# A change to a kernel

A Trainium2 kernel in raw Bass. Each change is traced through the code before it is run; then its result is given, and at the end why.

## The inputs

From the reference program:

~~~python
kernel_name = 'mk_gnn_ffn_d1_gnn_r8_68f33d'
~~~

The reference program's inputs, by name, type and shape:

~~~text
x: float32 [6250, 256]
src: int32 [106250]
dst: int32 [106250]
edge_weight: float32 [106250]
L0_gnn_W: float32 [256, 256]
L0_gnn_a1: float32 [256, 1]
L0_gnn_a2: float32 [256, 1]
L0_ffn_W_fx: float32 [256, 512]
L0_ffn_b_fx: float32 [512]
L0_ffn_W_x: float32 [256, 512]
L0_ffn_b_x: float32 [512]
L0_ffn_W_slice: float32 [64, 64]
L0_ffn_b_slice: float32 [64]
L0_ffn_W_q: float32 [64, 64]
L0_ffn_W_k: float32 [64, 64]
L0_ffn_W_v: float32 [64, 64]
L0_ffn_W_out: float32 [512, 256]
L0_ffn_b_out: float32 [256]
L0_ffn_temperature: float32 [1, 8, 1, 1]
~~~

## The kernel

This version passes the check below. Parts that the changes do not touch are left out, as marked.

~~~python
import numpy as np
from contextlib import ExitStack
import concourse.bass as bass
from concourse import mybir
F32 = mybir.dt.float32
BF16 = mybir.dt.bfloat16
I32 = mybir.dt.int32
U8 = mybir.dt.uint8
ALU = mybir.AluOpType
ACT = mybir.ActivationFunctionType
AX = mybir.AxisListType
P = 128
N = 6250
F = 256
# ... lines 15 to 19 left out
EC = -(-(ECOL + 1) // 32) * 32
T1 = 6
PB1 = T1 * P + P
NT1 = NB * T1
TS = 12
TQ = TS + 1
T = NT1 + NB * TQ
OV = -(-(E // P + NB) // 2) * 2
PB = TQ * P + P
OFF = NB * PB1
LL = OFF + NB * PB + OV * P + (EC - ECOL) * P
SL = 18
RING = SL - 1
CH = 4
GC = 32
HC = GC // 2
RUN = 80
NG = EC // GC
HS = HC + 1
VB = 2 * NB
G1 = 8
STEPS = {2: range(0, 4), 3: range(4, 9), 4: range(9, 14), 5: range(14, 19), 6: range(19, 24), 7: range(24, 25)}
WG = 3
# ... lines 43 to 47 left out
GW = F + 1
# ... lines 49 to 56 left out
        self.eng, self.sem, self.n, self.loop, self.per = eng, sem, 0, 0, 0
# ... lines 58 to 67 left out
def build(nc, x, src, dst, ew, W, a1, a2, W_fx, b_fx, W_x, b_x, W_slice, b_slice, W_q, W_k, W_v,
          W_out, b_out, temp, out, gtab, srt, ovs):
    with ExitStack() as ctx:
        def sb(name, shape, dt=F32):
            return ctx.enter_context(nc.sbuf_tensor(name, shape, dt))
        def sem(name):
            return ctx.enter_context(nc.semaphore(name))
        bank = [ctx.enter_context(nc.psum_tensor(f"bank{i}", [P, 512], F32)) for i in range(8)]
# ... lines 76 to 78 left out
        accf = big[:, 0:NB * GW]
        srec = sb("srec", [P, 2, T])
        RW = max(SL * GW, 4736)
        SW = max(SL * P, 2308)
        rows_t = sb("rows", [P, RW])
        rows = rows_t[:, 0:SL * GW].rearrange("p (u w) -> p u w", w=GW)
        S_t = sb("S", [P, SW])
        S = S_t[:, 0:SL * P].rearrange("p (u r) -> p u r", r=P)
# ... lines 87 to 94 left out
        carve = Carve(big, NB * GW, 4 * NB * P)
# ... lines 96 to 101 left out
        rankf = carve(EC)
# ... lines 103 to 107 left out
        cnt, ntf, ctf, base = carve(NB), carve(NB), carve(NB), carve(NB)
# ... lines 109 to 131 left out
        ring1 = carve(NT1, I32)
        lof1 = carve(NT1)
        carve = Carve(big, 0, NB * GW)
# ... lines 135 to 145 left out
        vals2 = bank[4][:, 0:2 * GC].rearrange("p (v j) -> p v j", j=GC)
        rank2 = bank[4][:, 2 * GC:3 * GC]
# ... lines 148 to 165 left out
        orow = carve(GW)
        oS = carve(P)
        carve = Carve(S_t, 0, SW)
        Wg = carve(2 * GW).rearrange("p (k w) -> p k w", k=2)
        Gt = carve(2 * GW).rearrange("p (k w) -> p k w", k=2)
# ... lines 171 to 210 left out
        RI, ZD, ZA, EX, LG, LD, VA, LV, RS, NW, NM = range(11)
# ... lines 212 to 218 left out
        ring_i = sb("ring_i", [P, 2, CH * TQ], I32)
        loi = sb("loi", [P, CH * TQ], I32)
        pki = sb("pki", [P, CH * TQ], I32)
        lof = sb("lof", [P, 2, CH * TQ])
        ovr = sb("ovr", [P, 2, GW])
        ag = sb("ag", [P, GW])
# ... lines 225 to 262 left out
        s_base = sem("s_base")
        s_bs = sem("s_bs")
        s_cp = sem("s_cp")
        s_tot = sem("s_tot")
# ... lines 267 to 270 left out
        s_quad = sem("s_quad")
        s_hs = sem("s_hs")
        s_hv = sem("s_hv")
        s_put = sem("s_put")
# ... lines 275 to 313 left out
        s_idx = sem("s_idx")
        s_row = [sem(f"s_row{u}") for u in range(SL)]
        s_more = sem("s_more")
        s_evac = sem("s_evac")
        s_pd = [sem(f"s_pd{k}") for k in range(2)]
        s_list = [sem(f"s_list{k}") for k in range(2)]
# ... lines 320 to 326 stand in the diff
        s_w3z = sem("s_w3z")
        s_w3 = sem("s_w3")
        s_z1 = sem("s_z1")
        s_l1 = sem("s_l1")
        s_l2 = sem("s_l2")
        s_zs = sem("s_zs")
# ... lines 333 to 361 left out
        for i, w in enumerate((W_q, W_k, W_v)):
            late += [(W3[k * G:(k + 1) * G, i, k * G:(k + 1) * G], w) for k in range(2)]
        LAST = NB - 1
        def turn(n):
            return n % SL
        def turns(n):
            return n // SL + 1
        def before(n):
            return n - SL + 1
        def slot(b, u):
            return (b * TS + u) % RING if u < TS else SL - 1
# ... lines 373 to 379 stand in the diff
            n = b * TS + u - RING
# ... lines 381 to 387 stand in the diff
        SEEN = {t: NT1 + i + 1 for i, t in enumerate(built)}
        def blocks(p):
            return [b for b in (2 * p, 2 * p + 1) if b < NB]
        early = {g: (max(0, 16 * (g - G1 - 1)), max(0, 16 * (g - G1))) for g in range(G1, NG)}
        EARLY = early[NG - 1][1]
        LAG, SLAG = 9, 5
        def share(g, late):
# ... lines 395 to 400 stand in the diff
            sp.wait_ge(s_clear, 1)
            for t, a in ((rowi, src), (coli, dst), (ewf, ew)):
                sp.dma_start(t[:, 0:ECOL], a[0:P * ECOL].rearrange("(p j) -> p j", p=P)).then_inc(s_edge, 16)
                sp.dma_start(t[0:EREST, ECOL:ECOL + 1],
                             a[P * ECOL:E].rearrange("(p j) -> p j", j=1)).then_inc(s_edge, 16)
            sp.wait_ge(s_clear, 3)
# ... lines 407 to 421 left out
            def half(lo, hi, sem):
                for k in range(2):
                    d = srec[:, k, lo * T1:hi * T1].rearrange("p (b t) -> p b t", t=T1)
                    a = srt[k * LL + lo * PB1:k * LL + hi * PB1, :].rearrange("(b q) o -> b (q o)", q=PB1)
                    sp.dma_start(d, a[:, 0:T1 * P].rearrange("b (p t) -> p b t", t=T1)).then_inc(sem, 16)
            sp.wait_ge(s_run, 32 * G1)
# ... lines 428 to 431 left out
            sp.wait_ge(s_run, 32 * NG)
# ... lines 433 to 439 left out
            def lists(lo, hi, sem):
                for k in range(2):
                    d = srec[:, k, NT1 + lo * TQ:NT1 + hi * TQ].rearrange("p (b t) -> p b t", t=TQ)
                    a = srt[k * LL + OFF + lo * PB:k * LL + OFF + hi * PB, :].rearrange("(b q) o -> b (q o)", q=PB)
                    sp.dma_start(d[:, :, 0:TS], a[:, 0:TS * P].rearrange("b (p t) -> p b t", t=TS)).then_inc(sem, 16)
                    sp.dma_start(d[:, :, TS:TQ], a[:, TS * P:TQ * P].rearrange("b (p t) -> p b t", t=1),
# ... lines 446 to 485 left out
        def _(pool):
            pool.iota(iota[:, :], pattern=[[1, P]], base=0, channel_multiplier=0,
                      allow_small_or_imprecise_dtypes=True).then_inc(s_const, 1)
            pool.iota(iotap[:, :], pattern=[[1, 1]], base=0, channel_multiplier=1,
                      allow_small_or_imprecise_dtypes=True).then_inc(s_const, 1)
            pool.iota(slotf[:, ECOL:EC], pattern=[[P, EC - ECOL]], base=OFF + NB * PB + OV * P, channel_multiplier=1,
                      allow_small_or_imprecise_dtypes=True).then_inc(s_const, 1)
            for t, o, w in ((firstc, 0, PB1), (firstd, OFF, PB)):
                pool.iota(t[0:VB, :], pattern=[[1, 1]], base=o, channel_multiplier=w,
# ... lines 495 to 497 left out
            def send(g, h):
                k = g % 2
                if g == 0 and h == 0:
                    pool.wait_ge(s_zdma, 32)
                else:
                    pool.wait_ge(s_run, g * 32 + h * 16)
                pool.wait_ge(s_idx0, g + (1 + h))
                pool.wait_ge(s_out, g + 1)
                pool.sem_inc(s_tick, 1)
# ... lines 507 to 519 stand in the diff
                        bass.IndirectOffsetOnAxis(ap=ring1[:, n:n + 1], axis=0)).then_inc(s_row[turn(n)], 16)
            for g in range(G1):
                for h in range(2):
# ... lines 523 to 540 stand in the diff
                for n, t in enumerate((packf, ewf)):
                    if n == 1 or not start:
                        pool.wait_ge(s_scat[k], i * 32 * U + n * 16 * U)
                    if n == 1:
                        pool.sem_inc(s_tick, 1)
                        pool.tensor_scalar(ring_s[:, k, :], ring_s[:, k, :], LL, None, ALU.add)
# ... lines 547 to 563 left out
            with pool.If_ne(slow, 0):
# ... lines 565 to 567 left out
                pool.iota(iota_t, pattern=[[1, OV]], base=0, channel_multiplier=0,
# ... lines 569 to 576 left out
            def gather(b):
                if b % CH == 0:
                    pool.wait_ge(s_idx, 3 + b // CH)
                needed = pool.to_reg(pool.value_load(neededi[0:1, 0, b:b + 1], min_val=0, max_val=1))
                def tile(u, sem):
                    n = (b % CH) * TQ + u
                    pool.indirect_dma_start(
                        rows[:, slot(b, u), :], None, gtab[:, :],
# ... lines 585 to 594 stand in the diff
            for b in range(NB):
                gather(b)
        @block.vector
        def _(dve):
            step = Chain(dve, s_dve)
# ... lines 600 to 616 left out
            v.tensor_copy(buckets.rearrange("p b h j -> p b (h j)"), iotab[:, 0:NB].unsqueeze(2).broadcast_to([P, NB, GC]))
# ... lines 618 to 627 left out
            step(v.tensor_scalar(tmpi, rowi, P - 1, None, ALU.bitwise_and))
            step(v.tensor_copy(hif, sloti))
            step(v.tensor_copy(hib, sloti))
            step(v.scalar_tensor_tensor(tmpi, coli, 7, tmpi, ALU.logical_shift_left, ALU.bitwise_or))
            v.tensor_copy(packf, tmpi).then_inc(s_pack, 1)
# ... lines 633 to 639 stand in the diff
                                     buckets, ALU.is_equal))
                v.tensor_tensor(folded[k], flags4[k][:, :, :, 1:HC // 2 + 1], flags4[k][:, :, :, HC // 2 + 1:HS],
                                ALU.add).then_inc(s_flag, 1)
# ... lines 643 to 649 stand in the diff
                                        flags4[k][:, :, h, 1:HS].rearrange("p b j -> p j b"),
                                        w.unsqueeze(2).broadcast_to([P, HC, NB]), ALU.mult)
                m.then_inc(s_hv, 1)
            def ranks(g):
                k = g % 2
                dve.wait_ge(s_bs, g + 1)
                if g <= G1 + 1:
                    step(v.tensor_tensor_scan(run, reset, flags[k], 0.0, ALU.mult, ALU.add))
                else:
                    for lo in range(0, 2 * NB, 25):
                        n = min(25, 2 * NB - lo) * HS
                        m = v.tensor_tensor_scan(run[:, lo * HS:lo * HS + n], reset2[:, 0:n], flags[k][:, lo * HS:lo * HS + n],
                                                 0.0, ALU.mult, ALU.add)
                    step(m)
# ... lines 664 to 693 stand in the diff
                if g == G1 - 1:
                    v.tensor_scalar(part[0:VB, 5:6], bank[2][0:VB, 0:1], float(T1 * P), None, ALU.is_gt)
                    v.tensor_copy(idx[:, 1 - k, 0:1], firstd[0:VB, :]).then_inc(s_idx0, 1)
                else:
                    v.tensor_scalar(idx[:, 1 - k, 0:1], bank[2][0:VB, 0:1], float(most), at[0:VB, :],
                                    ALU.min, ALU.add).then_inc(s_idx0, 1)
            def gate(p):
# ... lines 701 to 708 left out
                v.reciprocal(Gt[:, 0:n, F:GW], sm[:, 0:n, 1:2]).then_inc(s_gr, n)
            def steps(g, lo, hi):
                for p in list(STEPS.get(g, ()))[lo:hi]:
                    gate(p)
            flag(0)
            flag(1)
            ranks(0)
            counts(0)
            for h in range(2):
                values(0, h)
            quad(0)
            for h in range(2):
                hot(0, h)
            flag(2)
            dve.wait_ge(s_w, 16 * len(wloads))
            for k in range(2):
                step(v.tensor_tensor_reduce(xn1[:, k, :], Wg[:, k, 0:F], a2b, 1.0, 0.0, ALU.mult, ALU.add,
                                            accum_out=Wg[:, k, F:GW]))
# ... lines 727 to 737 left out
            def bias():
                step(v.tensor_tensor(bxr.rearrange("p (h g) -> p h g", g=G), bxr.rearrange("p (h g) -> p h g", g=G),
                                     tb[0:3, :].unsqueeze(2).broadcast_to([3, H, G]), ALU.mult))
                step(v.tensor_copy(bxh, bxr))
                step(v.tensor_tensor(bxr, bxr, bxh, ALU.subtract))
                step(v.tensor_copy(bxm, bxr))
                step(v.tensor_tensor(bxr, bxr, bxm, ALU.subtract))
                step(v.tensor_scalar(bxf, bxh, pick[:, 0:1], None, ALU.mult))
                step(v.scalar_tensor_tensor(bxf, bxm, pick[:, 1:2], bxf, ALU.mult, ALU.add))
                v.scalar_tensor_tensor(P3[:, :], bxr, pick[:, 2:3], bxf, ALU.mult, ALU.add).then_inc(s_p3, 1)
# ... lines 748 to 769 left out
            place(0)
            ranks(1)
            counts(1)
            for h in range(2):
                values(1, h)
            quad(1)
            for h in range(2):
                hot(1, h)
            def decode(r, low, ring, rows_, n):
                step(v.tensor_copy(r, rows_))
                step(v.tensor_scalar(n, r, P - 1, None, ALU.bitwise_and))
                v.tensor_copy(low, n)
                v.tensor_scalar(ring, r, 7, None, ALU.logical_shift_right).then_inc(s_idx, 1)
            def decode1(lo, hi, i):
# ... lines 784 to 827 stand in the diff
            step(v.tensor_scalar(part[:, 1:2], part[:, 0:1], float(RUN), None, ALU.is_gt))
            step(v.tensor_scalar(part[0:VB, 2:3], bank[2][0:VB, 0:1], float(TQ * P), None, ALU.is_gt))
            step(v.tensor_tensor(part[0:VB, 1:2], part[0:VB, 1:2], part[0:VB, 2:3], ALU.max))
            v.tensor_tensor(part[0:VB, 1:2], part[0:VB, 1:2], part[0:VB, 5:6], ALU.max)
            step(v.memset(part[:, 4:5], 0.0))
            v.tensor_scalar(part[0:NB, 4:5], bank[2][0:NB, 0:1], float(TS * P), None, ALU.is_gt).then_inc(s_long, 1)
# ... lines 834 to 839 left out
            step(v.tensor_tensor_scan(sumf, ones[0:1, 0:NB], neededf, 0.0, ALU.mult, ALU.add))
            v.tensor_scalar(neededi[:, 1, :], sumf, 16.0, None, ALU.mult).then_inc(s_need, 1)
            dve.wait_ge(s_slow, 1)
            slow = dve.to_reg(dve.value_load(slowi[0:1, 0:1], min_val=0, max_val=1))
            select1(range(EARLY + 6, NT1))
# ... lines 845 to 851 stand in the diff
                gstep(v.memset(slotf[:, 0:ECOL], 0.0))
                with dve.Fori(0, NB // Q) as i:
                    gstep.enter(i, 0, Q + 1)
                    for q in range(Q):
                        gstep(v.tensor_scalar(scan, hif, iota[:, ds(i * Q + q, 1)], 0.0, ALU.is_equal, ALU.add,
# ... lines 857 to 861 left out
                gstep(v.tensor_scalar(limit[:, :], first[:, :], float(TQ * P), None, ALU.add))
                dve.wait_ge(s_pre, 1)
                gstep(v.tensor_scalar(ntf[:, :], bank[0][:, 64:64 + NB], float(-TQ * P), 0.0, ALU.add, ALU.max))
# ... lines 865 to 871 left out
                gstep(v.tensor_tensor(base[:, :], first[:, :], bank[0][:, 0:NB], ALU.add))
                gstep(v.tensor_scalar(base[:, :], base[:, :], -1.0, None, ALU.add))
                v.tensor_scalar(novi[:, :], ctf[0:1, NB - 1:NB], 1.0, None, ALU.max).then_inc(s_nov, 1)
                dve.wait_ge(s_nov, 1)
                with dve.Fori(0, NB) as b:
                    gstep.enter(b, 0, 6)
                    gstep(v.tensor_scalar(mask[:, :], hif, iota[:, ds(b, 1)], None, ALU.is_equal))
                    gstep(v.tensor_tensor_scan(scan, onesb[:, :], mask[:, :], base[:, ds(b, 1)], ALU.mult, ALU.add))
# ... lines 880 to 886 left out
            with dve.If_ne(slow, 0):
# ... lines 888 to 896 left out
                for c in range(2):
                    w = OV // 2
                    v.tensor_scalar(ge[0:1, c * w:(c + 1) * w], bank[1 + c][0:1, 0:w], float(LAST), float(GW),
# ... lines 900 to 905 left out
                with dve.Fori(0, nov) as t:
# ... lines 907 to 915 left out
                    off = dve.value_load(offi[0:1, ds(t, 1)], min_val=0, max_val=LAST * GW)
                    dve.wait_ge(s_oseg, t + 1)
                    v.tensor_tensor(accf[:, ds(off, GW)], accf[:, ds(off, GW)], bank[0][:, 0:GW], ALU.add).then_inc(s_oadd, 1)
# ... lines 919 to 921 left out
            def decode2(c):
                n = min(CH, NB - c * CH) * TQ
                lo = NT1 + c * CH * TQ
                decode(pki[:, 0:n], lof[:, c % 2, 0:n], ring_i[:, c % 2, 0:n], srec[:, 0, lo:lo + n], loi[:, 0:n])
                dve.wait_ge(s_idx, 3 + c)
# ... lines 927 to 940 stand in the diff
                if b == LAST:
                    step(v.tensor_tensor(ag[:, F:GW], ag[:, F:GW], padf[:, :], ALU.add))
            def heads(t):
                return t.rearrange("p (h g) -> p h g", g=G)
            def largest(b):
# ... lines 946 to 958 left out
            def gnn(b):
                step(v.reciprocal(col(RI), ag[:, F:GW]))
# ... lines 961 to 991 left out
            select(0, 0, TQ)
# ... lines 993 to 995 left out
            for b in range(NB):
# ... lines 997 to 1000 left out
                if b < LAST:
                    select(b + 1, 9, TQ)
# ... lines 1003 to 1029 left out
            def halves(dst, psum, last=None):
# ... lines 1031 to 1048 left out
            for lo in (0, G):
                m = v.tensor_tensor(ad[lo:lo + G, :, lo:lo + G], al[lo:lo + G, :, :],
                                    nrm[lo:lo + G, 2, :].unsqueeze(2).broadcast_to([G, NP2, G]), ALU.mult)
# ... lines 1052 to 1071 left out
        def _(act):
            a = nc.scalar
            a.preload_act_table_set("natural_log_exp_and_others")
            step = Chain(act, s_act)
            def guess(n, d, t, v):
                act.wait_ge(s_var, n)
                step(a.activation(t, v, ACT.Ln))
# ... lines 1079 to 1091 stand in the diff
            def xnorm(p):
                for k, b in enumerate(blocks(p)):
                    if p:
                        act.wait_ge(s_xt, b - 1)
                    a.activation(xn1[:, k, :], res[:, b, :], ACT.Identity,
                                 bias=nmr[:, b:b + 1], scale=rstd[:, b:b + 1]).then_inc(s_xn, 1)
            def xtrans(p):
                for k, b in enumerate(blocks(p)):
# ... lines 1100 to 1103 left out
            def gate(p):
                for k, b in enumerate(blocks(p)):
# ... lines 1106 to 1108 left out
                    a.activation(sm[:, k, 0:1], bank[3 + k][:, F:GW], ACT.Exp, scale=-1.0).then_inc(s_gx, 1)
            def gated(p):
                for k, b in enumerate(blocks(p)):
                    act.wait_ge(s_gr, b + 1)
                    a.activation(Gt[:, k, 0:F], bank[3 + k][:, 0:F], ACT.Identity, bias=zcol[:, 0:1],
                                 scale=Gt[:, k, F:GW]).then_inc(s_gt, 1)
            def evac(ns):
                for n in ns:
# ... lines 1117 to 1123 stand in the diff
                        act.wait_ge(s_evac, b + 1)
                        act.dma_start(ovs[:, b, :], ovr[:, k, :]).then_inc(s_pd[k], 16)
            front(0)
            front(1)
            for k in range(2):
                act.wait_ge(s_wxt, k + 1)
# ... lines 1130 to 1134 left out
            runs_out(0)
            front(2)
            guess(1, rstd[:, :], lnv[:, :], nwt[:, :])
            act.wait_ge(s_rs, 1)
            last = None
            for g in range(2, G1 + 1):
                todo = list(STEPS.get(g, ()))
                if todo and last is not None:
                    gate(last)
                for i, p in enumerate(todo):
                    if i and last is not None:
                        gate(last)
                    xnorm(p)
                    if i == 0:
                        front(g + 1)
                        runs_out(g - 1)
                    xtrans(p)
                    if last is not None:
                        gated(last)
                    last = p
                if not todo:
                    gate(last)
# ... lines 1157 to 1170 stand in the diff
                act.wait_ge(s_l1, b * 2 + 1)
                a.activation(col(LG), col(EX), ACT.Ln, bias=1.0).then_inc(s_l1, 1)
                if b:
                    act.wait_ge(s_x1, b)
                a.activation(pos[:, :], ag[:, 0:F], ACT.Relu, scale=col(RI)).then_inc(s_rel, 1)
                act.wait_ge(s_l2, b + 1)
# ... lines 1177 to 1185 left out
                a.activation(xn[:, b % 3, :], res[:, b, :], ACT.Identity,
                             bias=col(NM), scale=col(RS)).then_inc(s_xn, 1)
# ... lines 1188 to 1196 left out
            def keep(b):
# ... lines 1198 to 1202 left out
                for c in range(NP2):
                    m = a.activation(swt[:, c, b * P:b * P + n], bank[7][:, c * P:c * P + n], ACT.Identity, bias=zcol[:, 0:1],
# ... lines 1205 to 1217 left out
            for c in range(2, NP2):
                m = a.activation(Mn[:, c, :], bank[3][:, (c % 2) * F:(c % 2 + 1) * F], ACT.Identity, bias=zcol[:, 0:1],
# ... lines 1220 to 1237 left out
            load(1, 1, True)
            with act.Fori(1, NB // 2) as i:
                for k in range(2):
                    load(i * 2 + k, k, False)
            load(LAST, 0, False)
        @block.tensor
# ... lines 1244 to 1249 stand in the diff
                if g:
# ... lines 1251 to 1257 stand in the diff
                    pe.wait_ge(s_out, g - 1)
# ... lines 1259 to 1265 stand in the diff
                    pe.wait_ge(s_hs, g * 2 + h + 1)
                for j in range(lo, hi):
# ... lines 1268 to 1274 stand in the diff
            def total(g):
                k = g % 2
                fresh = g in (0, G1)
                pe.wait_ge(s_cp, g + 1)
                if g:
                    pe.wait_ge(s_idx0, g + 1)
# ... lines 1281 to 1287 stand in the diff
                    t = nc.tensor.transpose(ps[:, c * P:(c + 1) * P], src[:, c * P:(c + 1) * P], ident[:, :])
                t.then_inc(s_xt, 1)
            def xtrans(p):
                for k, b in enumerate(blocks(p)):
                    if p:
                        pe.wait_ge(s_xc, b - 1)
                    transposes(b, xn1[:, k, :], bank[6 + k])
            def support(p):
                for k, b in enumerate(blocks(p)):
                    pe.wait_ge(s_xc, b + 1)
                    if p:
# ... lines 1299 to 1312 stand in the diff
            pe.wait_ge(s_w, 16 * len(wloads))
            for k in range(2):
                for c in range(NP2):
                    t = nc.tensor.transpose(bank[6 + k][:, c * P:(c + 1) * P], Wxr[:, k, c // 2, (c % 2) * P:(c % 2 + 1) * P], ident[:, :])
                t.then_inc(s_wxt, 1)
            pe.wait_ge(s_wxc, 3)
            for c in range(NP2):
                for k in range(2):
                    mm(bank[4 + k][:, c * P:(c + 1) * P], WxT[:, c, k * P:(k + 1) * P], Ws2[:, :])
                m = mm(bank[3][0:3, c * P:(c + 1) * P], bxc3[:, c, :], Ws2[:, :])
            m.then_inc(s_wxs, 1)
            quads(0)
            total(0)
            put(0, 0)
            put(0, 1)
            above(2)
            pe.wait_ge(s_wxd, 1)
            quads(1)
            total(1)
            put(1, 0)
            put(1, 1)
            for g in range(2, G1):
# ... lines 1335 to 1341 left out
                above(g + 1)
                first(0)
                quads(g)
                total(g)
                second(0)
                put(g, 0, 0, HC // 2)
                first(1)
                put(g, 0, HC // 2, HC)
                second(1)
                put(g, 1, 0, HC // 2)
                first(2)
                put(g, 1, HC // 2, HC)
                second(2)
# ... lines 1355 to 1377 stand in the diff
                pe.wait_ge(s_cnt, 1)
                mm(bank[0][:, 0:NB], lower, cnt[:, :])
                mm(bank[0][:, 64:64 + NB], ones[:, :], cnt[:, :]).then_inc(s_pre, 1)
                pe.wait_ge(s_nov, 1)
                nov = pe.value_load(novi[0:1, 0:1], min_val=1, max_val=OV)
                mm(bank[0][0:NB, 128:129], ctf[0:1, :], ones[0:1, 0:1]).then_inc(s_ctc, 1)
                pe.wait_ge(s_ge, 2)
                for c in range(2):
                    w = OV // 2
                    m = mm(bank[1 + c][0:1, 0:w], ones[0:NB, 0:1], ge[0:NB, c * w:(c + 1) * w])
                m.then_inc(s_gs, 1)
                pe.wait_ge(s_off, 1)
                with pe.Fori(0, nov) as t:
# ... lines 1391 to 1393 left out
                    mm(bank[0][:, 0:GW], oS, orow).then_inc(s_oseg, 1)
            pe.wait_ge(s_zs, 1)
            pe.wait_ge(s_need, 1)
            pe.wait_ge(s_out, NG)
# ... lines 1398 to 1400 left out
            for c in (2, 3):
                mm(bank[c][:, :], zrow[0:1, 0:P], Wxs[0:1, 0, :], True, False)
            def segment(b, lo, hi):
                for u in range(lo, hi):
                    if u < TS:
                        pe.wait_ge(s_row[slot(b, u)], 16 * filled(b, u))
                    else:
                        pe.wait_ge(s_more, pe.value_load(neededi[0:1, 1, b:b + 1], min_val=16, max_val=16 * NB))
# ... lines 1409 to 1415 stand in the diff
                mm(bank[4][:, :], ones3[:, :], P3[:, :], True, False)
                pe.wait_ge(s_xc, b + NB + 1)
                mm(bank[4][:, :], xT[:, 0:P], Wxs[:, 0, :], False, False)
                mm(bank[4][:, :], xT[:, P:F], Wxs[:, 1, :], False, True).then_inc(s_lm, 1)
            def sums(b):
                w = lg[:, b % 2, :]
# ... lines 1422 to 1427 left out
                for c in range(NP2):
                    m = mm(bank[2 + c // 2][:, (c % 2) * F:(c % 2 + 1) * F], w[:, c * P:(c + 1) * P], xn[:, b % 3, :], False, False)
                m.then_inc(s_M, 1)
            segment(0, 0, TQ)
            for b in range(NB):
# ... lines 1433 to 1440 left out
                if b < LAST:
                    segment(b + 1, 9, TQ)
# ... lines 1443 to 1461 left out
            for c in range(NP2):
                o = bank[7][:, c * P:(c + 1) * P]
                cs = slice(c * P, (c + 1) * P)
                mm(o, Wfx[:, 0, cs], MnT[:, 0, cs], True, False)
                mm(o, Wfx[:, 1, cs], MnT[:, 1, cs], False, False)
                m = mm(o, bfx[:, cs], nbT[:, cs], False, True)
            m.then_inc(s_mid, 1)
            waitmic()
            for c in range(NP2):
                mm(bank[4][:, c * P:(c + 1) * P], W3[:, 0, :], tokd[:, c, :])
                mm(bank[5][:, c * G:(c + 1) * G], W3[:, 1, :], tokc[:, c, :])
                m = mm(bank[6][:, c * P:(c + 1) * P], tokd[:, c, :], W3[:, 2, :])
            m.then_inc(s_mid, 1)
            waitmic(1, 1)
            for c in range(NP2):
                m = mm(bank[7][:, c * G:(c + 1) * G], qd[:, c, :], kc[:, c, :])
# ... lines 1478 to 1483 left out
            for c in range(NP2):
                m = mm(bank[5][:, c * P:(c + 1) * P], vd[:, c, :], aT[:, c, :])
            m.then_inc(s_mid, 1)
            waitmic()
            for c in range(NP2):
                m = mm(bank[6 + c // 2][:, (c % 2) * F:(c % 2 + 1) * F], oT[:, c, :], Wo[:, c, :])
            m.then_inc(s_mid, 1)
            waitmic(1, 1)
            def product(b, k, first):
# ... lines 1493 to 1495 left out
                for c in range(NP2):
                    m = mm(bank[4 + k][:, 0:F], stg[:, k, c * P:(c + 1) * P], Pm[:, c, :], c == 0, c == NP2 - 1)
# ... lines 1498 to 1507 left out
def kernel(**inputs):
# ... lines 1509 to 1519 left out
    gtab = nc.dram_tensor("gated_rows_dram", (NB * P, GW), F32, kind="Internal").ap()
    srt = nc.dram_tensor("sorted_edges_dram", (2 * LL, 1), F32, kind="Internal").ap()
    ovs = nc.dram_tensor("overflow_sums_dram", (P, NB, GW), F32, kind="Internal").ap()
# ... lines 1523 to 1525 left out
~~~

## The check

Each version is built for the chip and then run in the instruction-level simulator with its race detector on. The run must end, and the outputs must be finite and agree with the reference within bounds. A version can fail by a data race, a semaphore race, a deadlock, NaN or inf, wrong values, a read of memory that it has not written, or a refusal by the build. The simulator fills memory that was never written with NaN and refuses most reads of bytes that still belong to an earlier tile.

## Change 1, to the kernel above

~~~diff
--- before.py
+++ after.py
@@ -320,7 +320,7 @@
         s_p3 = sem("s_p3")
         s_nacc = sem("s_nacc")
         s_S = sem("s_S")
-        s_seg = sem("s_seg")
+        s_mark = sem("s_mark")
         s_rel = sem("s_rel")
         s_ex = sem("s_ex")
         s_x1 = sem("s_x1")
@@ -373,7 +373,7 @@
         def filled(b, u):
             return (b * TS + u) // RING + 1 + (NT1 + SL - 1 - slot(b, u)) // SL
         def order(b, u):
-            return NT1 + b * TQ + u
+            return N1 + b * TQ + u
         def freed(b, u):
             if u == TS and b:
                 return order(b - 1, TS) + 1
@@ -381,7 +381,7 @@
             if u < TS and n >= 0:
                 return order(n // TS, n % TS) + 1
             s = slot(b, u)
-            return s + ((NT1 - 1 - s) // SL) * SL + 1
+            return MARK[s + ((NT1 - 1 - s) // SL) * SL]
         built = [(0, u) for u in range(TQ)] + [(1, u) for u in range(5)]
         for b in range(NB):
             built += [(b + 1, u) for u in range(5, TQ) if b + 1 < NB] + [(b + 2, u) for u in range(5) if b + 2 < NB]
@@ -395,6 +395,37 @@
             lo, hi = (max(0, n - late) for n in early[g])
             cuts = [lo + (hi - lo) * i // 4 for i in range(5)]
             return [range(cuts[i], cuts[i + 1]) for i in range(4)]
+        REST = [range(EARLY - LAG, EARLY - 4), range(EARLY - 4, EARLY + 1), range(EARLY + 1, EARLY + 6)]
+        REST += [range(n, min(n + 4, NT1)) for n in range(EARLY + 6, NT1, 4)]
+        GP = G1 + 1
+        MARK = {}
+        def mark(*names):
+            n = max(MARK.values(), default=0) + 1
+            for t in names:
+                MARK[t] = n
+        for g in range(GP, NG):
+            t = share(g, LAG)
+            mark(*t[0], ("tot", g))
+            if g > GP:
+                mark(("put", g - 1, 0))
+                mark(*t[1], ("put", g - 1, 1))
+            else:
+                mark(*t[1])
+            if g + 1 < NG:
+                mark(("base", g + 1))
+            mark(*t[2])
+            mark(*t[3])
+        mark(*REST[0], ("put", NG - 1, 0))
+        mark(*REST[1], ("put", NG - 1, 1))
+        for t in REST[2:]:
+            mark(*t)
+        N1 = max(MARK.values())
+        def total_at(g):
+            return (s_mark, MARK["tot", g]) if g >= GP else (s_tot, g + 1)
+        def put_at(g, h):
+            return (s_mark, MARK["put", g, h]) if g >= GP else (s_put, g * 2 + h + 1)
+        def base_at(g):
+            return (s_mark, MARK["base", g]) if g > GP else (s_base, g + 1)
         block = ctx.enter_context(nc.Block())
         @block.sync
         def _(sp):
@@ -507,13 +538,15 @@
                 pool.indirect_dma_start(
                     srt[:, :], bass.IndirectOffsetOnAxis(ap=idx[:, k, h:h + 1], axis=0),
                     runs[k][:, h * RUN:(h + 1) * RUN], None).then_inc(s_run, 16)
+            seen1 = [0]
             def fetch1(lo, hi):
                 for n in range(lo, hi):
                     if n == 0 or n == CH * T1:
                         pool.wait_ge(s_idx, 1 if n == 0 else 2)
                         pool.sem_inc(s_tick, 1)
-                    if n % WG == 0 and n >= SL:
-                        pool.wait_ge(s_seg, before(min(n + WG, NT1) - 1))
+                    if n >= SL and MARK[n - SL] > seen1[0]:
+                        seen1[0] = MARK[n - SL]
+                        pool.wait_ge(s_mark, seen1[0])
                         pool.sem_inc(s_tick, 1)
                     pool.indirect_dma_start(
                         rows[:, turn(n), :], None, gtab[:, :],
@@ -523,18 +556,31 @@
                     send(g, h)
             pool.wait_ge(s_gd[0], 16 * (NB // 2 + 1))
             pool.wait_ge(s_gd[1], 16 * (NB // 2))
-            for g in range(G1 + 1, NG):
+            for g in range(GP, NG):
                 lo, hi = early[g]
-                fetch1(lo, lo + 10)
-                send(g - 1, 0)
-                fetch1(lo + 10, lo + 14)
-                send(g - 1, 1)
-                fetch1(lo + 14, hi)
-            fetch1(EARLY, EARLY + 4)
+                if g == GP:
+                    fetch1(lo, lo + 10)
+                    send(g - 1, 0)
+                    fetch1(lo + 10, lo + 14)
+                    send(g - 1, 1)
+                    fetch1(lo + 14, hi)
+                elif g == GP + 1:
+                    fetch1(lo, hi)
+                else:
+                    fetch1(lo, lo + 4)
+                    send(g - 2, 0)
+                    fetch1(lo + 4, lo + 10)
+                    send(g - 2, 1)
+                    fetch1(lo + 10, hi)
+            fetch1(EARLY, EARLY + 3)
+            send(NG - 2, 0)
+            fetch1(EARLY + 3, EARLY + 6)
+            send(NG - 2, 1)
+            fetch1(EARLY + 6, EARLY + 14)
             send(NG - 1, 0)
-            fetch1(EARLY + 4, EARLY + 8)
+            fetch1(EARLY + 14, EARLY + 16)
             send(NG - 1, 1)
-            fetch1(EARLY + 8, NT1)
+            fetch1(EARLY + 16, NT1)
             pool.wait_ge(s_slow, 1)
             slow = pool.to_reg(pool.value_load(slowi[0:1, 0:1], min_val=0, max_val=1))
             def scatter(i, k, start=False):
@@ -585,10 +631,10 @@
                         bass.IndirectOffsetOnAxis(ap=ring_i[:, b // CH % 2, n:n + 1], axis=0)).then_inc(sem, 16)
                 for u in range(TS):
                     if u % WG == 0:
-                        pool.wait_ge(s_seg, max(freed(b, w) for w in range(u, u + WG)))
+                        pool.wait_ge(s_mark, max(freed(b, w) for w in range(u, u + WG)))
                         pool.sem_inc(s_tick, 1)
                     tile(u, s_row[slot(b, u)])
-                pool.wait_ge(s_seg, freed(b, TS))
+                pool.wait_ge(s_mark, freed(b, TS))
                 pool.sem_inc(s_tick, 1)
                 with pool.If_ne(needed, 0):
                     tile(TS, s_more)
@@ -633,7 +679,7 @@
             def flag(g):
                 k = g % 2
                 if g >= 2:
-                    dve.wait_ge(s_base, g - 1)
+                    dve.wait_ge(*base_at(g - 2))
                 step(v.tensor_tensor(flags4[k][:, :, :, 1:HS],
                                      hib[:, g * GC:(g + 1) * GC].rearrange("p (h j) -> p h j", h=2).unsqueeze(1)
                                      .broadcast_to([P, NB, 2, HC]),
@@ -643,7 +689,7 @@
             def values(g, h):
                 k = g % 2
                 if g:
-                    dve.wait_ge(s_put, g * 2 + h - 1)
+                    dve.wait_ge(*put_at(g - 1, h))
                 for i, t in enumerate((packf, ewf)):
                     w = vals2[:, i, h * HC:(h + 1) * HC] if g > G1 + 1 else t[:, g * GC + h * HC:g * GC + (h + 1) * HC]
                     m = v.tensor_tensor(hot_v[h][:, :, i, :],
@@ -664,30 +710,37 @@
             def counts(g):
                 k = g % 2
                 if g >= 2:
-                    dve.wait_ge(s_tot, g)
+                    dve.wait_ge(*total_at(g - 1))
                 for h in range(2):
                     m = v.tensor_tensor(cntp[k][:, h, :, :],
                                         run4[:, :, h, HC:HS].rearrange("p b o -> p o b").broadcast_to([P, 2, NB]),
                                         flags4[k][:, :, h, 0:1].rearrange("p b o -> p o b").broadcast_to([P, 2, NB]),
                                         ALU.subtract)
                 m.then_inc(s_cp, 1)
+                if g > GP:
+                    dve.wait_ge(*total_at(g - 1))
                 v.tensor_tensor(halved(prod, HC), run4[:, :, :, 1:HS], flags4[k][:, :, :, 1:HS], ALU.mult).then_inc(s_prod, 1)
             def quad(g):
                 at = rank2 if g > G1 + 1 else rankf[:, g * GC:(g + 1) * GC]
-                dve.wait_ge(s_quad, g + 1)
+                if g >= GP:
+                    dve.wait_ge(*total_at(g))
+                else:
+                    dve.wait_ge(s_quad, g + 1)
                 step(v.tensor_reduce(at, bank[1 + 4 * (g % 2)][:, F:F + P].rearrange("p (q j) -> p j q", j=GC), AX.X, ALU.add))
                 if g > G1 + 1:
-                    v.tensor_copy(rankf[:, g * GC:(g + 1) * GC], rank2)
+                    m = v.tensor_copy(rankf[:, g * GC:(g + 1) * GC], rank2)
+                    if g == NG - 1:
+                        step(m)
             def hot(g, h):
                 if g:
-                    dve.wait_ge(s_put, g * 2 + h - 1)
+                    dve.wait_ge(*put_at(g - 1, h))
                 r = rank2[:, h * HC:(h + 1) * HC] if g > G1 + 1 else rankf[:, g * GC + h * HC:g * GC + (h + 1) * HC]
                 v.tensor_tensor(hot_s[h], r.unsqueeze(2).broadcast_to([P, HC, RUN]),
                                 iota1[:, 0:RUN].unsqueeze(1).broadcast_to([P, HC, RUN]), ALU.is_equal).then_inc(s_hs, 1)
             def place(g):
                 k = g % 2
                 at, most = (firstc, T1 * P) if g < G1 else (firstd, TQ * P)
-                dve.wait_ge(s_tot, g + 1)
+                dve.wait_ge(*total_at(g))
                 if g:
                     dve.wait_ge(s_run, g * 32 - 16)
                 v.tensor_scalar(idx[:, k, 1:2], bank[2][0:VB, 1:2], float(most), at[0:VB, :], ALU.min, ALU.add)
@@ -784,44 +837,60 @@
                 dve.wait_ge(s_list[i], 32)
                 decode(tmpi[:, lo:hi], lof1[:, lo:hi], ring1[:, lo:hi], srec[:, 0, lo:hi], sloti[:, lo:hi])
                 dve.wait_ge(s_idx, i + 1)
+            seen1 = [0]
             def select1(ns):
                 for n in ns:
-                    if n >= SL:
-                        dve.wait_ge(s_seg, before(n))
+                    if n >= SL and MARK[n - SL] > seen1[0]:
+                        seen1[0] = MARK[n - SL]
+                        dve.wait_ge(s_mark, seen1[0])
                     v.tensor_scalar(S[:, turn(n), :], iota[:, :], lof1[:, n:n + 1], srec[:, 1, n:n + 1],
                                     ALU.is_equal, ALU.mult).then_inc(s_S, 1)
-            for g in range(2, NG):
-                tiles = share(g, SLAG) if g >= G1 else [()] * 4
-                if g == G1 + 1:
+            for g in range(2, GP):
+                ranks(g)
+                steps(g - 1, 2, 3)
+                counts(g)
+                flag(g + 1)
+                place(g - 1)
+                steps(g - 1, 3, 4)
+                values(g, 0)
+                steps(g - 1, 4, 5)
+                values(g, 1)
+                steps(g, 0, 1)
+                quad(g)
+                hot(g, 0)
+                steps(g, 1, 2)
+                hot(g, 1)
+                if g == 4:
+                    bias()
+            for g in range(GP, NG):
+                tiles = share(g, SLAG)
+                if g == GP:
                     for k in range(2):
                         dve.wait_ge(s_gd[k], 16 * len(range(k, NB, 2)))
                     decode1(0, CH * T1, 0)
                     step(v.tensor_copy(reset2, reset[:, 0:25 * HS]))
                 ranks(g)
-                steps(g - 1, 2, 3)
                 counts(g)
+                if g > GP:
+                    quad(g - 1)
+                    hot(g - 1, 0)
+                    hot(g - 1, 1)
                 if g + 1 < NG:
                     flag(g + 1)
                 place(g - 1)
-                steps(g - 1, 3, 4)
                 select1(tiles[0])
-                if g > G1 + 1:
+                select1(tiles[1])
+                if g > GP:
                     step(v.tensor_copy(vals2, packew.rearrange("p (v n) -> p v n", v=2)[:, :, g * GC:(g + 1) * GC]))
                 values(g, 0)
-                steps(g - 1, 4, 5)
-                select1(tiles[1])
+                select1(tiles[2])
                 values(g, 1)
-                steps(g, 0, 1)
-                quad(g)
-                hot(g, 0)
-                select1(tiles[2])
-                steps(g, 1, 2)
-                hot(g, 1)
-                if g == 4:
-                    bias()
-                if g == G1 + 1:
+                if g == GP:
                     decode1(CH * T1, NT1, 1)
                 select1(tiles[3])
+            quad(NG - 1)
+            hot(NG - 1, 0)
+            hot(NG - 1, 1)
             place(NG - 1)
             select1(range(EARLY - SLAG, EARLY + 6))
             step(v.tensor_reduce(part[:, 0:1], rankf, AX.X, ALU.max))
@@ -845,7 +914,7 @@
             with dve.If_ne(slow, 0):
                 gstep = Chain(dve, s_gen)
                 dve.wait_ge(s_run, 32 * NG)
-                dve.wait_ge(s_seg, NT1)
+                dve.wait_ge(s_mark, N1)
                 v.tensor_scalar(lower, iota[:, :], iotap[:, 0:1], None, ALU.is_gt)
                 v.memset(onesb, 1.0)
                 v.memset(accf, 0.0)
@@ -927,14 +996,14 @@
             def select(b, lo, hi):
                 for u in range(lo, hi):
                     n = (b % CH) * TQ + u
-                    dve.wait_ge(s_seg, freed(b, u))
+                    dve.wait_ge(s_mark, freed(b, u))
                     v.tensor_scalar(S[:, slot(b, u), :], iota[:, :], lof[:, b // CH % 2, n:n + 1],
                                     srec[:, 1, NT1 + b * TQ + u:NT1 + b * TQ + u + 1], ALU.is_equal, ALU.mult).then_inc(s_S, 1)
             def feat(b):
                 return res[:, ds(b, 1), :].rearrange("p o f -> p (o f)")
             def take(b):
                 k = b % 2
-                dve.wait_ge(s_seg, order(b, TS) + 1)
+                dve.wait_ge(s_mark, order(b, TS) + 1)
                 dve.wait_ge(s_ov[k], 16 * (b // 2 + 1))
                 v.tensor_tensor(ag[:, :], bank[k][:, 0:GW], ovr[:, k, :], ALU.add).then_inc(s_ev, 1)
                 dve.wait_ge(s_ev, b + 1)
@@ -1079,13 +1148,13 @@
                 a.activation(d, t, ACT.Exp, scale=-0.5).then_inc(s_rs0, 1)
             def front(g):
                 k = g % 2
-                act.wait_ge(s_base, g + 1)
+                act.wait_ge(*base_at(g))
                 if g >= 2:
                     act.wait_ge(s_cp, g - 1)
                 a.copy(flags4[k][:, :, :, 0], bank[0][:, 0:2 * NB].rearrange("p (b h) -> p b h", h=2)).then_inc(s_bs, 1)
             def runs_out(g):
                 k = g % 2
-                act.wait_ge(s_put, g * 2 + 2)
+                act.wait_ge(*put_at(g, 1))
                 if g >= 2:
                     act.wait_ge(s_run, g * 32 - 32)
                 a.copy(runs[k], bank[1 + 4 * k][0:VB, 0:2 * RUN]).then_inc(s_out, 1)
@@ -1117,7 +1186,7 @@
                     if n % T1 == T1 - 1:
                         b = n // T1
                         k = b % 2
-                        act.wait_ge(s_seg, n + 1)
+                        act.wait_ge(s_mark, MARK[n])
                         if b >= 2:
                             act.wait_ge(s_pd[k], 16 * (b // 2))
                         a.copy(ovr[:, k, :], bank[6 + k][:, 0:GW]).then_inc(s_evac, 1)
@@ -1157,14 +1226,23 @@
                     gated(last)
                     front(g + 1)
                     runs_out(g - 1)
-            for g in range(G1 + 1, NG):
-                runs_out(g - 1)
-                for i, ns in enumerate(share(g, LAG)):
-                    evac(ns)
-                    if i == 0 and g + 1 < NG:
-                        front(g + 1)
+            for g in range(GP, NG):
+                tiles = share(g, LAG)
+                if g == GP:
+                    runs_out(g - 1)
+                evac(tiles[0])
+                evac(tiles[1])
+                if g > GP:
+                    runs_out(g - 1)
+                if g + 1 < NG:
+                    front(g + 1)
+                evac(tiles[2])
+                evac(tiles[3])
+            evac(REST[0])
+            evac(REST[1])
             runs_out(NG - 1)
-            evac(range(EARLY - LAG, NT1))
+            for ns in REST[2:]:
+                evac(ns)
             def main(b):
                 act.wait_ge(s_z1, b + 1)
                 a.activation(col(EX), col(ZA), ACT.Exp).then_inc(s_l1, 1)
@@ -1244,6 +1322,11 @@
         def _(pe):
             def mm(o, l, r, start=True, stop=True):
                 return nc.tensor.matmul(o, l, r, start=start, stop=stop, skip_group_check=True)
+            def tell(m, own, *name):
+                if name in MARK:
+                    m.then_inc(s_mark, 1)
+                else:
+                    m.then_inc(own, 1)
             def above(g):
                 k = g % 2
                 pe.wait_ge(s_flag, g + 1)
@@ -1251,7 +1334,7 @@
                     pe.wait_ge(s_bs, g)
                 for j in range(HC // 2):
                     m = mm(bank[0][:, 0:VB], lowerb, folded[k][:, :, :, j], j == 0, j == HC // 2 - 1)
-                m.then_inc(s_base, 1)
+                tell(m, s_base, "base", g)
             def quads(g):
                 pe.wait_ge(s_prod, g + 1)
                 if g >= 2:
@@ -1259,7 +1342,8 @@
                 for n in range(0, NB * GC, P):
                     w = min(P, NB * GC - n)
                     m = mm(bank[1 + 4 * (g % 2)][:, F:F + w], identb, prod[:, n:n + w], n == 0, n + P >= NB * GC)
-                m.then_inc(s_quad, 1)
+                if g < GP:
+                    m.then_inc(s_quad, 1)
             def put(g, h, lo=0, hi=HC):
                 if lo == 0:
                     pe.wait_ge(s_hv, g * 2 + h + 1)
@@ -1268,7 +1352,7 @@
                     m = mm(bank[1 + 4 * (g % 2)][0:VB, h * RUN:(h + 1) * RUN], hot_v[h][:, j, :, :].rearrange("p v b -> p (v b)"),
                            hot_s[h][:, j, :], j == 0, j == HC - 1)
                 if hi == HC:
-                    m.then_inc(s_put, 1)
+                    tell(m, s_put, "put", g, h)
             def add(lo, hi, k, h, start=False):
                 return mm(bank[2][0:VB, lo:hi], cntp[k][:, h, :, :].rearrange("p v b -> p (v b)"),
                           oneb[:, lo:hi], start, False)
@@ -1281,7 +1365,7 @@
                 if not fresh:
                     add(1, 2, 1 - k, 1)
                 add(0, 2, k, 0, fresh)
-                add(0, 1, k, 1).then_inc(s_tot, 1)
+                tell(add(0, 1, k, 1), s_tot, "tot", g)
             def transposes(n, src, ps):
                 pe.wait_ge(s_xn, n + 1)
                 for c in range(2):
@@ -1299,14 +1383,16 @@
                         pe.wait_ge(s_gt, b - 1)
                     mm(bank[3 + k][:, 0:GW], xT1[:, k, 0:P], Wg[:, 0, :], True, False)
                     mm(bank[3 + k][:, 0:GW], xT1[:, k, P:F], Wg[:, 1, :], False, True).then_inc(s_gm, 1)
-            def segment1(ns):
+            def segment1(ns, last=True):
                 for n in ns:
                     b, u = divmod(n, T1)
                     pe.wait_ge(s_row[turn(n)], 16 * turns(n))
                     pe.wait_ge(s_S, n + 1)
                     if u == 0 and b >= 2:
                         pe.wait_ge(s_evac, b - 1)
-                    mm(bank[6 + b % 2][:, 0:GW], S[:, turn(n), :], rows[:, turn(n), :], u == 0, u == T1 - 1).then_inc(s_seg, 1)
+                    m = mm(bank[6 + b % 2][:, 0:GW], S[:, turn(n), :], rows[:, turn(n), :], u == 0, u == T1 - 1)
+                if last and len(ns):
+                    m.then_inc(s_mark, 1)
             pe.wait_ge(s_dve, 2)
             above(0)
             above(1)
@@ -1355,23 +1441,35 @@
                 for i in (3, 4):
                     first(i)
                     second(i)
-            for g in range(G1, NG):
+            quads(G1)
+            total(G1)
+            above(GP)
+            put(G1, 0)
+            put(G1, 1)
+            for g in range(GP, NG):
                 tiles = share(g, LAG)
-                segment1(tiles[0])
+                segment1(tiles[0], False)
                 quads(g)
                 total(g)
+                if g > GP:
+                    put(g - 1, 0)
+                segment1(tiles[1], g == GP)
+                if g > GP:
+                    put(g - 1, 1)
                 if g + 1 < NG:
                     above(g + 1)
-                segment1(tiles[1])
-                put(g, 0)
                 segment1(tiles[2])
-                put(g, 1)
                 segment1(tiles[3])
-            segment1(range(EARLY - LAG, EARLY + 6))
+            segment1(REST[0], False)
+            put(NG - 1, 0)
+            segment1(REST[1], False)
+            put(NG - 1, 1)
+            segment1(REST[2])
             pe.wait_ge(s_long, 1)
             nc.tensor.transpose(bank[0][0:1, 0:P], part[:, 1:2], ident[:, :])
             nc.tensor.transpose(bank[0][0:1, P:2 * P], part[:, 4:5], ident[:, :]).then_inc(s_longt, 1)
-            segment1(range(EARLY + 6, NT1))
+            for ns in REST[3:]:
+                segment1(ns)
             pe.wait_ge(s_slow, 1)
             slow = pe.to_reg(pe.value_load(slowi[0:1, 0:1], min_val=0, max_val=1))
             with pe.If_ne(slow, 0):
@@ -1409,7 +1507,7 @@
                     pe.wait_ge(s_S, SEEN[b, u])
                     if u == 0 and b >= 2:
                         pe.wait_ge(s_ev, b - 1)
-                    mm(bank[b % 2][:, 0:GW], S[:, slot(b, u), :], rows[:, slot(b, u), :], u == 0, u == TQ - 1).then_inc(s_seg, 1)
+                    mm(bank[b % 2][:, 0:GW], S[:, slot(b, u), :], rows[:, slot(b, u), :], u == 0, u == TQ - 1).then_inc(s_mark, 1)
             def logits(b):
                 if b:
                     pe.wait_ge(s_ls, b)
~~~

### Trace

1. Hunks in order.
- `s_seg` becomes `s_mark`.
- `order` is based on `N1`. `freed` falls back to `MARK[...]`.
- New `REST`, `GP`, `MARK`, `total_at`, `put_at`, `base_at`.
- Pool: `fetch1` waits on marks, and each `send` moves later (`g - 2`).
- `gather`, `select`, `take` and the slow path wait on `s_mark`.
- DVE: `flag`, `values`, `counts`, `quad`, `hot`, `place` change waits. `quad`/`hot` of g-1 move into iteration g.
- ACT: `front`, `runs_out`, `evac` change waits and order.
- PE: `tell`, fewer increments, and `put(g-1)` after `total(g)` (banks 0, 1, 2, 5, 6, 7).

2. Constants. N=6250 gives NB=49, NT1=294, GP=9. E is left out. The inputs have 106250 edges, so NG=26 and EARLY=272. The pattern repeats every g.

3. Do PE increments equal `MARK`?
- g=9: `share(9,9)` has cuts 0,1,3,5,7. The table gives {0,tot}=1, {1,2}=2, base10=3, {3,4}=4, {5,6}=5. PE: tile 0 silent, `total` +1, `segment1(tiles[1], g == GP)` +1, `above(10)` +1, +1, +1. Equal.
- g=10: cuts 7,11,15,19,23. Table: tot, put(9,0), t1 with put(9,1), base11, t2, t3, so six. PE emits the same six in the same order.
- g=25: no base, so five.
- Tail: `REST[0]`=263..267 with put(25,0), `REST[1]`=268..272 with put(25,1), `REST[2]`=273..277, then four groups of four to 293, so seven.
- N1 = 5+90+5+7 = 107 on both sides. Main segments add one per tile, matching `order(b,u)+1`.
- `above(9)` is not in `MARK`, so it is the tenth `s_base`, and `base_at(9)` asks for 10. `put(8,h)` uses `s_put` 17+h.

4. Is a mark on a later matmul valid for an earlier tile? The Trainium skill's TensorE page states that matmuls complete in program order and that one increment on the last is sound. `MARK` is monotone in n, so skipping a wait when `MARK[n - SL] <= seen1[0]` is covered. Only PE increments `s_mark`, so no different increment can meet a wait.

5. Could PE, ACT, DVE and Pool wait in a cycle? Take iteration g and count tiles from 16(g-10). PE tiles: t0 7..10, t1 11..14, t2 15..18, t3 19..22. DVE selects: 11..14, 15..18, 19..22, 23..26. Pool's section g: 16..31.
- `total(g)` needs `s_idx0` g+1, that is `place(g-1)`, which needs `s_run` (g-1)*32-16, that is `send(g-2,0)`. Pool gets there after relative tile 19, whose slot needs tile 1, in t2 of g-1. Its `s_out` g-1 is `runs_out(g-2)`, done in ACT iteration g-1. No dependence on `total(g)`.
- `send(g-2,1)` comes after relative tile 25, needing tile 7, marked by tot(g). Nothing before tot(g) needs it: `place(g-1)` asks only for the first half. Closed.
- `put(g-1,1)` follows t1, whose selects are `select1(tiles[0])`, before `values(g,0)`. Closed.
- DVE's last select, 26, needs tile 8, marked by tot(g). Fine.
- PE block starts need evac of tile n-7. Mark groups hold at most five tiles, so that mark is always earlier. For t3, tile 22 can need tile 15; ACT passes `runs_out(g-1)`, which waits `s_run` (g-2)*32. That is `send(g-3,1)`, in Pool section g-1. Closed.

6. First trips. DVE iteration 9 skips `quad(8)` because the earlier loop did it. `place(8)` needs `s_run` 240, finished sends. Pool reaches tile 24 and waits `s_idx` 2, from `decode1(CH * T1, NT1, 1)` after `values(9,1)`, which needs put(8,1), issued by PE before its loop. `place(9)` in iteration 10 needs `send(8,0)`, after tiles 0..9. `quads(11)` needs `s_out` 10, `runs_out(9)` in ACT iteration 10, whose `s_run` wait is 256, satisfied.

7. Tail. DVE's loop ends with tile 266 selected; PE's `REST[0]` needs 267, selected after `place(25)`. That needs `s_run` 784, `send(24,0)`, after fetch 274, which needs tile 256 (t2 of 25). `hot(25,h)` needs only put(24,h). No cycle. Pool's tile 285 needs tile 267, marked by put(25,0). `send(25,0)` needs `runs_out(25)`, after put(25,1), after tile 272. PE tile 270 needs evac of tile 263, done by `evac(REST[0])`. Tile 282 needs evac of 275, marked after 277; ACT first passes `runs_out(25)`, whose `s_run` 768 is `send(23,1)`, issued after fetch 265. Tiles 276 and 288 need 269 and 281, both in earlier groups. Closed.

8. PSUM banks 1 and 5. `quads(g)` and `put(g-1)` use opposite banks, so `put`'s start flag cannot clear the other group. `quads(g)` waits `s_out` g-1, the reader of the same bank. DVE `quad(g-1)` reads bank parity g-1 while PE may hold `put(g-1,0)`: could they meet? `put` waits for `s_hs`, raised by `hot(g-1,0)` after the `step` of `quad`. Does ACT meet `quad(g)`? `runs_out(g-1)` is on the other parity, and `runs_out(g-2)` finished before `quads(g)`. Also, `s_prod` g+1 comes after `quad(g-2)`. No collision.

9. Removed `s_quad` for g>=9. `quad` waits `total_at(g)`, later on PE than `quads(g)`. `prod` rewrite: deferring `quad` loses its old protection, but `if g > GP: dve.wait_ge(*total_at(g - 1))` restores it; for g=9, `quad(8)` already waited. `cntp[k]`, read by `total(g-1)`, is guarded by the wait on `total_at(g - 1)` at the head of `counts`. `total(g)` against DVE's read of bank 2 is held by `s_idx0`.

10. Other buffers.
- `hot_s[h]` and `hot_v[h]` wait for put of the previous g.
- `flags4`/`folded` wait for `base_at(g-2)`. `front` waits `s_cp` g-1, for the `flags4` column it overwrites.
- `idx`: `place(g)` overwrites entries of `send(g-2,1)` and `send(g-1,0)`, both in `s_run` >= g*32-16.
- `runs[k]`: `s_run` g*32-32.
- `rank2` is written and read by DVE only, with `step` between. The final `rankf` copy has its own `step` before `tensor_reduce(part, rankf)`.
- `vals2` is reloaded after `values(g-1,1)`, with the `step` of `ranks(g)` between, and the load is stepped.

11. Main phase. `freed` for b=0, and for b=1 with u<5, returns the mark of the last pass-one tile in that slot; the others use `order`. `SEEN` still counts `s_S`, one per select, unchanged. The slow path waits N1=107. `s_tick` increments change in number; no printed line waits on it, and the rest is left out.

12. Weighing. Counts agree, every dependency points backward, and no bank is shared unordered. The riskiest new access is `counts(g)` writing `prod` before `quad(g-1)`, closed by the added `total_at(g - 1)` wait. The riskiest ordering is the delayed `send`, closed by `place` needing only its first half. Residual risk lies in left-out lines. The forecast is that it passes.

Verdict before the run: it passes the check (chance of passing: 88 in 100).

### Result

The version passed the check. It also gave the right result on a Trainium2 chip.

## Why change 1 passed

A near version deadlocked:

~~~text
DeadlockException: Deadlock detected!
simulate(): machine quiescent with 21 timeline(s) still parked — deadlock:
  core 0 I-11166: parked on SemWait { wait: SyncWait { sync_type: semaphore, id: 130, ant_name: Some("s_put"), wait_mode: sem_ge_imm, wait_value: Some(18), wait_reg: None }, receive_overhead_ns: 4 }
  core 0 I-117: parked on SemWait { wait: SyncWait { sync_type: semaphore, id: 136, ant_name: Some("s_slow"), wait_mode: sem_ge_imm, wait_value: Some(1), wait_reg: None }, receive_overhead_ns: 0 }
[cut]
~~~

From that version to this one:

~~~diff
--- before.py
+++ after.py
@@ -409,5 +409,7 @@
             if g > GP:
                 mark(("put", g - 1, 0))
-            mark(*t[1], ("put", g - 1, 1))
+                mark(*t[1], ("put", g - 1, 1))
+            else:
+                mark(*t[1])
             if g + 1 < NG:
                 mark(("base", g + 1))
@@ -727,5 +729,7 @@
                 step(v.tensor_reduce(at, bank[1 + 4 * (g % 2)][:, F:F + P].rearrange("p (q j) -> p j q", j=GC), AX.X, ALU.add))
                 if g > G1 + 1:
-                    v.tensor_copy(rankf[:, g * GC:(g + 1) * GC], rank2)
+                    m = v.tensor_copy(rankf[:, g * GC:(g + 1) * GC], rank2)
+                    if g == NG - 1:
+                        step(m)
             def hot(g, h):
                 if g:
~~~

The easiest place to break is the hand-over at `GP = G1 + 1`, which is 9. PE picks its semaphore by `if name in MARK:` in `tell`, while the waiters pick by number: `put_at` returns `s_put` for g below `GP`. The two tests agree only if `MARK` holds no put of chunk 8. The rule is in the code: both sides must choose the same semaphore for each event.

In this version the first trip of the marking loop takes `else: mark(*t[1])`, so `("put", 8, 1)` is not a key. The last matmul of `put(G1, 1)` raises `s_put` to 18. PE's loop also matches the table at g = 9: `segment1(tiles[1], g == GP)` gives the mark for tiles 1 and 2.

The near version ran `mark(*t[1], ("put", g - 1, 1))` at g = 9 too. Then `tell` sent that increment to `s_mark`. Chunks 0 to 7 give 16 and `put(8, 0)` gives 17, so `s_put` stops at 17. The message shows a wait for `s_put` at 18, which is `put_at(8, 1)`. The parked instruction is likely `values(9, 1)` or `runs_out(8)`, since the message names no engine. The `s_slow` wait for 1 is likely downstream.

The trace in hindsight. The forecast was right. Step 3 decided it: its list for g = 9 has no put, and it records "`put(8,h)` uses `s_put` 17+h". It did not spell out that membership in `MARK` and the comparison with `GP` are separate tests, which is where the near version failed. Step 9 is right that `prod` is not rewritten before `quads(g-1)` has read it, but it gives the wrong reason. `counts` already begins with `if g >= 2:` and a wait on `total_at(g - 1)`, and PE issues `total(g-1)` after `quads(g-1)`. For `prod`, deferring `quad` therefore lost no protection, and the added `if g > GP:` wait only repeats the first one. Step 12 repeats this error when it says that the added wait closes the access. Recounted: five marks at g = 9, 90 for g = 10 to 24, five at g = 25 and seven in the tail give 107. Step 1 is also too broad where it says that each `send` moves later: at g = 9 Pool still sends chunk 8 where it did before. Neither error changes the forecast. Steps 2, 3 and 7 rest on NG=26 and EARLY=272, taken from the 106250 edges because the size lines are left out. The pass settles the doubt about a wait cycle for the tested input, and the chip gave the right result as well.

To carry over. When events move from per-purpose semaphores to one shared counter, check at the first chunk of the new scheme that the signalling test (here a key in `MARK`) and the waiting test (here g against `GP`) choose the same semaphore for every event.
